# A change to a kernel

A Trainium2 kernel in raw Bass. Each change is traced through the code before it is run; then its result is given, and at the end why.

## The inputs

From the reference program:

~~~python
kernel_name = 'mk_conv_seq_d1_conv_nchw256_r4_8aa79f'
~~~

The reference program's inputs, by name, type and shape:

~~~text
x: float32 [16, 64, 16, 16]
L0_conv_norm1_g: float32 [64]
L0_conv_norm1_b: float32 [64]
L0_conv_in_w: float32 [192, 64]
L0_conv_in_b: float32 [192]
L0_conv_out_w: float32 [64, 64]
L0_conv_out_b: float32 [64]
L0_conv_proj_w: float32 [64, 64]
L0_conv_proj_b: float32 [64]
L0_conv_norm2_g: float32 [64]
L0_conv_norm2_b: float32 [64]
L0_conv_fc1_w: float32 [256, 64]
L0_conv_fc1_b: float32 [256]
L0_conv_fc2_w: float32 [64, 256]
L0_conv_fc2_b: float32 [64]
~~~

## The kernel

This version passes the check below. Parts that the changes do not touch are left out, as marked.

~~~python
from contextlib import ExitStack
import numpy as np
import concourse.bass as bass
from concourse import mybir
F32 = mybir.dt.float32
F32R = mybir.dt.float32r
ALU = mybir.AluOpType
ACT = mybir.ActivationFunctionType
AX = mybir.AxisListType
B, C, HH, WW = 16, 64, 16, 16
WIN, SHIFT = 8, 4
HEADS = 8
D = C // HEADS
HIDDEN = 4 * C
EPS = 1e-6
P = 128
TOK = HH * WW
TILES = B // 2
L = WIN * WIN
PAIRS = TOK // L
BLK = TOK // P
GRP = BLK * 2
M2 = HIDDEN // P
STEP = 2 * TOK
STEPS = TILES // 2
ALL = TILES * TOK
NV = 12
G1, B1, BQ, OUTB, PROJB, G2, B2, FC2B, FC1B = 0, 1, 2, 5, 6, 7, 8, 9, 10
NM = 12
EARLY = P + NM + NV + 3 * C
LATE = P + HIDDEN + M2 * C + 2 * P
def swin_block_kernel(nc, x_tok_d, x_ch_d, early_d, late_d, out_d):
    ctx = ExitStack()
    with ctx:
        def sb(name, shape, dtype=F32):
            return ctx.enter_context(nc.sbuf_tensor(name, shape, dtype))
        def bank(name):
            return ctx.enter_context(nc.psum_tensor(name, [P, 512], F32))
        def sem(name):
            return ctx.enter_context(nc.semaphore(name))
# ... lines 41 to 43 left out
        late = sb("late", [P, LATE])
        ident = early[:, 0:P]
        half_mask = early[:, P:P + 2]
        head_mask = early[:, P + 2:P + 2 + HEADS]
        row_mask = early[:, P + 10:P + 12]
        vec = early[:, P + NM:P + NM + NV]
        w_in_t = early[:, P + NM + NV:EARLY]
        perm_v = late[:, 0:P]
        w_fc1_t = late[:, P:P + HIDDEN]
        w_fc2_t = late[:, P + HIDDEN:P + HIDDEN + M2 * C]
        out_w_x = late[0:C, LATE - 2 * P:LATE - P]
        proj_w_t = late[0:C, LATE - P:LATE]
        w_qkv = sb("w_qkv", [P, 3, P])
        b_qkv = sb("b_qkv", [P, 4])
        w_out = sb("w_out", [P, 2, C])
        b_out = sb("b_out", [P, 1])
        w_fc1 = sb("w_fc1", [P, HIDDEN])
        w_fc1_r = sb("w_fc1_r", [P, 2, HIDDEN], F32R)
        b_fc1 = sb("b_fc1", [P, M2])
        stats1 = sb("stats1", [P, 2, GRP, 6])
        mv1 = sb("mv1", [P, 2, GRP, 2])
        var1 = sb("var1", [P, 2, GRP])
        rstd1 = sb("rstd1", [P, 2, GRP])
        stats2 = sb("stats2", [P, 2, GRP, 6])
        mv2 = sb("mv2", [P, 2, GRP, 2])
        var2 = sb("var2", [P, 2, GRP])
        rstd2 = sb("rstd2", [P, 2, GRP])
        minus_half = sb("minus_half", [P, GRP])
        xhat = sb("xhat", [P, 2, TOK])
        zhat = sb("zhat", [P, 2, TOK])
        xn = sb("xn", [P, 2, TOK])
        q_bd = sb("q_bd", [P, 2, PAIRS, P])
        k_ch = sb("k_ch", [P, 2, TOK])
        k_mask = sb("k_mask", [P, 2, PAIRS, HEADS, L])
        v_ch = sb("v_ch", [P, PAIRS, 2, L])
        v_z = sb("v_z", [P, 2, PAIRS, P])
        row_max = sb("row_max", [P, 2, HEADS], F32R)
        minus_ident = sb("minus_ident", [P, P], F32R)
# ... lines 82 to 94 left out
        ps_u = [bank("ps_u0"), bank("ps_u1")]
        ps_m0, ps_m1, ps_m2 = bank("ps_m0"), bank("ps_m1"), bank("ps_m2")
        ps_h = [ps_s[0], ps_s[1], ps_pt, ps_m0]
        ps_f = ps_u
        s_early, s_late = sem("s_early"), sem("s_late")
        s_xtok, s_xch = [sem(f"s_xtok{i}") for i in range(4)], sem("s_xch")
        s_ident = sem("s_ident")
        s_zero, s_wqkv, s_bps, s_bias, s_lps, s_latew = (
            sem("s_zero"), sem("s_wqkv"), sem("s_bps"), sem("s_bias"), sem("s_lps"), sem("s_latew"))
        s_st1, s_mv1, s_var1, s_rstd1, s_xhat, s_x1, s_xn = (
            sem("s_st1"), sem("s_mv1"), sem("s_var1"), sem("s_rstd1"), sem("s_xhat"), sem("s_x1"), sem("s_xn"))
        s_qk, s_qkch, s_kmask, s_v, s_vch, s_vt, s_vz = (
            sem("s_qk"), sem("s_qkch"), sem("s_kmask"), sem("s_v"), sem("s_vch"), sem("s_vt"), sem("s_vz"))
        s_scores, s_max, s_shifted, s_exp, s_sum, s_pt, s_ptsb, s_pv = (
            sem("s_scores"), sem("s_max"), sem("s_shifted"), sem("s_exp"), sem("s_sum"), sem("s_pt"),
            sem("s_ptsb"), sem("s_pv"))
# ... lines 111 to 113 left out
        s_st2, s_mv2, s_var2, s_rstd2, s_zhat, s_zt, s_z, s_zlow = (
            sem("s_st2"), sem("s_mv2"), sem("s_var2"), sem("s_rstd2"), sem("s_zhat"), sem("s_zt"), sem("s_z"),
            sem("s_zlow"))
        s_fc1, s_gelu, s_fc2, s_res = sem("s_fc1"), sem("s_gelu"), sem("s_fc2"), sem("s_res")
        s_out = [sem(f"s_out{s}") for s in range(STEPS)]
        XTOK = [(0, 1), (1, 2), (2, 4), (4, 8)]
        def xtok_load(k):
            return next(i for i, (a, b) in enumerate(XTOK) if a <= k < b)
        def tile_ok(k):
            return 0 <= k < TILES
# ... lines 124 to 139 left out
        def _(pe):
            def scores(k, b, p):
                if p == 0:
                    pe.wait_ge(s_kmask, k + 1)
                    pe.wait_ge(s_qkch, 3 * k + 3)
                if k * PAIRS + p >= 2:
                    pe.wait_ge(s_exp, k * PAIRS + p - 1)
                nc.tensor.matmul(ps_s[p % 2][:], q_bd[:, b, p, :],
                                 k_mask[:, b, p].rearrange("q h j -> q (h j)"),
                                 start=True, stop=True).then_inc(s_scores, 1)
            def shift_scores(k, b, p):
                if k * PAIRS + p == 0:
                    pe.wait_ge(s_ident, 1)
                pe.wait_ge(s_max, k * PAIRS + p + 1)
                nc.tensor.matmul(ps_s[p % 2][:], minus_ident[:],
                                 row_max[:, p % 2, :].unsqueeze(2).to_broadcast([P, HEADS, L]),
                                 start=False, stop=True, skip_group_check=True).then_inc(s_shifted, 1)
# ... lines 157 to 164 left out
            def weigh_values(k, b, p):
                pe.wait_ge(s_ptsb, k * PAIRS + p + 1)
                if p == 0:
                    pe.wait_ge(s_vz, 2 * k + 2)
                    if k >= 2:
                        pe.wait_ge(s_attn, k - 1)
                for hp in range(4):
                    ins = nc.tensor.matmul(ps_u[b][32 * hp:32 * hp + 32, p * P:(p + 1) * P],
                                           v_z[:, b, p, 32 * hp:32 * hp + 32],
                                           probs_t[:, p % 2, hp * P:(hp + 1) * P],
                                           start=True, stop=True, tile_position=(0, 32 * hp))
                ins.then_inc(s_pv, 1)
            def x_transpose(k, b):
                pe.wait_ge(s_xhat, k + 1)
                if k >= 1:
                    pe.wait_ge(s_vz, 2 * k)
                for n in range(BLK):
                    ins = nc.tensor.transpose(ps_m0[:, n * P:(n + 1) * P],
                                              xhat[:, b, n * P:(n + 1) * P], ident)
                ins.then_inc(s_x1, 1)
            def project_qk(k, b):
                pe.wait_ge(s_xn, k + 1)
                for i in range(2):
                    ins = nc.tensor.matmul(ps_m0[:, i * TOK:(i + 1) * TOK], w_qkv[:, i, :], xn[:, b, :],
                                           start=True, stop=True)
                ins.then_inc(s_qk, 1)
            def project_v(k, b):
                pe.wait_ge(s_qkch, 3 * k + 3)
                nc.tensor.matmul(ps_m0[:, 0:TOK], w_qkv[:, 2, :], xn[:, b, :],
                                 start=True, stop=True).then_inc(s_v, 1)
            def v_transpose(k, b):
                pe.wait_ge(s_vch, k + 1)
                if k == 0:
                    pe.wait_ge(s_late, 16)
                for p in range(PAIRS):
                    ins = nc.tensor.transpose(ps_m0[:, p * P:(p + 1) * P],
                                              v_ch[:, p].rearrange("q u j -> q (u j)"), perm_v)
                ins.then_inc(s_vt, 1)
            def recip_transpose(k, b):
                pe.wait_ge(s_recx, k + 1)
                if k >= 2:
                    pe.wait_ge(s_zlow, 2 * k - 2)
                for p in range(PAIRS):
                    ins = nc.tensor.transpose(
                        ps_m1[:, p * P:(p + 1) * P],
                        recip_x[:, p * HEADS:(p + 1) * HEADS, :].rearrange("q h e -> q (h e)"), ident)
                ins.then_inc(s_r, 1)
            def project_out(k, b):
                pe.wait_ge(s_attn, k + 1)
                if k == 0:
                    pe.wait_ge(s_latew, 3)
                if k >= 1:
                    pe.wait_ge(s_zhat, k)
                for w in range(2):
                    ins = nc.tensor.matmul(ps_m2[C * w:C * w + C, 0:TOK], w_out[:, w, :], attn[:, :, w, :],
                                           start=True, stop=True)
                ins.then_inc(s_proj, 1)
# ... lines 222 to 227 left out
            def z_transpose(k, b):
                pe.wait_ge(s_zhat, k + 1)
                pe.wait_ge(s_rsb, k + 1 + tile_ok(k + 1))
                for n in range(BLK):
                    ins = nc.tensor.transpose(ps_m1[:, n * P:(n + 1) * P],
                                              zhat[:, b, n * P:(n + 1) * P], ident)
                ins.then_inc(s_zt, 1)
            def fc1(s):
                pe.wait_ge(s_zlow, 4 * s + 4)
                if s == 0:
                    pe.wait_ge(s_latew, 7)
                for n in range(4):
                    w, m = n // M2, n % M2
                    if s >= 1:
# ... lines 242 to 257 left out
            def tile(t, b):
                last = t == TILES - 1
                for p in range(PAIRS):
                    nk, nb, np_ = (t, b, p + 1) if p + 1 < PAIRS else (t + 1, 1 - b, 0)
                    more = not (last and p == PAIRS - 1)
                    if more:
                        scores(nk, nb, np_)
                    transpose_probs(t, b, p)
                    if p >= 1:
                        weigh_values(t, b, p - 1)
                    elif tile_ok(t - 1):
                        weigh_values(t - 1, 1 - b, PAIRS - 1)
                    if p == 0:
                        if tile_ok(t + 1):
                            project_qk(t + 1, 1 - b)
                        if tile_ok(t - 1):
                            recip_transpose(t - 1, 1 - b)
                    if p == 1 and tile_ok(t + 1):
                        project_v(t + 1, 1 - b)
                    if p == 2:
                        if tile_ok(t + 1):
                            v_transpose(t + 1, 1 - b)
                        if tile_ok(t - 1):
                            project_out(t - 1, 1 - b)
                    if p == 3:
                        if tile_ok(t - 2):
                            z_transpose(t - 2, b)
                        if tile_ok(t + 2):
                            x_transpose(t + 2, b)
                        if tile_ok(t - 1):
                            y_transpose(t - 1, 1 - b)
                    if more:
                        shift_scores(nk, nb, np_)
            pe.wait_ge(s_early, 16)
            for i in range(3):
                for w in range(2):
                    ins = nc.tensor.matmul(ps_u[1][C * w:C * w + C, i:i + 1], w_in_t[0:C, i * C:(i + 1) * C],
                                           vec[0:C, B1:B1 + 1], start=True, stop=True)
            ins.then_inc(s_bps, 1)
            x_transpose(0, 0)
            pe.wait_ge(s_wqkv, 2)
            project_qk(0, 0)
            project_v(0, 0)
            pe.wait_ge(s_late, 16)
            pe.wait_ge(s_bias, 2)
            nc.tensor.matmul(ps_u[1][:, 0:C], out_w_x, proj_w_t[:, 0:C], start=True, stop=True)
            nc.tensor.matmul(ps_u[1][:, C:C + 1], proj_w_t, vec[0:C, OUTB:OUTB + 1],
                             start=True, stop=True)
            for m in range(M2):
                ins = nc.tensor.matmul(ps_u[1][:, C + 1 + m:C + 2 + m], w_fc1_t[0:C, m * P:(m + 1) * P],
                                       vec[0:C, B2:B2 + 1], start=True, stop=True)
            ins.then_inc(s_lps, 1)
            v_transpose(0, 0)
            scores(0, 0, 0)
            shift_scores(0, 0, 0)
            x_transpose(1, 1)
            for t in range(TILES):
                tile(t, t % 2)
            weigh_values(TILES - 1, 1, PAIRS - 1)
            fc1(0)
# ... lines 318 to 330 left out
        def _(dve):
            def bn_stats(k, b, groups, src, stats_b, s_st):
                for n in groups:
                    nc.vector.bn_stats(stats_b[:, b, n, :], src[:, n * C:(n + 1) * C]).then_inc(s_st, 1)
            def bn_aggr(k, b, stats_b, mv_b, s_st, s_mv):
                dve.wait_ge(s_st, GRP * k + GRP)
                for n in range(GRP):
                    ins = nc.vector.bn_aggr(mv_b[:, b, n, :], stats_b[:, b, n, :])
                ins.then_inc(s_mv, 1)
            def normalise(k, b, dst, src, mv_b, rstd_b, s_done):
                for n in range(GRP):
                    ins = nc.vector.tensor_scalar(dst[:, b, n * C:(n + 1) * C], src[:, n * C:(n + 1) * C],
                                                  mv_b[:, b, n, 0:1], rstd_b[:, b, n:n + 1],
                                                  op0=ALU.subtract, op1=ALU.mult)
                ins.then_inc(s_done, 1)
            def x_of(k):
                return x_tok[:, k * TOK:(k + 1) * TOK]
            def ln1_stats(k, b):
                dve.wait_ge(s_xtok[xtok_load(k)], 16)
                bn_stats(k, b, range(GRP), x_of(k), stats1, s_st1)
            def ln1_aggr(k, b):
                if k >= 2:
                    dve.wait_ge(s_rstd1, k - 1)
                bn_aggr(k, b, stats1, mv1, s_st1, s_mv1)
            def ln1_apply(k, b):
                dve.wait_ge(s_rstd1, k + 1)
                if k >= 2:
                    dve.wait_ge(s_x1, k - 1)
                normalise(k, b, xhat, x_of(k), mv1, rstd1, s_xhat)
            def ln2_stats(k, b):
                dve.wait_ge(s_yt, k + 1)
                bn_stats(k, b, range(GRP), ps_m2[:, 0:TOK], stats2, s_st2)
                bn_aggr(k, b, stats2, mv2, s_st2, s_mv2)
            def ln2_apply(k, b):
                dve.wait_ge(s_rstd2, k + 1)
                normalise(k, b, zhat, ps_m2[:, 0:TOK], mv2, rstd2, s_zhat)
            def z_low(k, b):
                for w in range(2):
                    dve.wait_ge(s_z, 2 * k + w + 1)
                    nc.vector.tensor_tensor(z_all[C:P, w, k * TOK:(k + 1) * TOK], ps_m1[w * C:(w + 1) * C, 0:TOK],
                                            z_all[0:C, w, k * TOK:(k + 1) * TOK],
                                            op=ALU.subtract).then_inc(s_zlow, 1)
            def find_max(k, b, p):
                dve.wait_ge(s_scores, k * PAIRS + p + 1)
                if k * PAIRS + p >= 2:
                    dve.wait_ge(s_shifted, k * PAIRS + p - 1)
                nc.vector.tensor_reduce(row_max[:, p % 2, :], ps_s[p % 2][:].rearrange("q (h j) -> q h j", h=HEADS),
                                        axis=AX.X, op=ALU.max).then_inc(s_max, 1)
            def sum_rows(k, b, p):
                dve.wait_ge(s_exp, k * PAIRS + p + 1)
                nc.vector.tensor_reduce(row_sum[:, b, p, :],
                                        probs[:, p % 2, :].rearrange("q (h j) -> q h j", h=HEADS),
                                        axis=AX.X, op=ALU.add).then_inc(s_sum, 1)
            def reciprocal(k, b):
                dve.wait_ge(s_sum, PAIRS * k + PAIRS)
                if k >= 1:
                    dve.wait_ge(s_recx, k)
                nc.vector.reciprocal(recip[:], row_sum[:, b].rearrange("q p h -> q (p h)")).then_inc(s_recip, 1)
            def normalise_attn(k, b):
                dve.wait_ge(s_pv, PAIRS * k + PAIRS)
                dve.wait_ge(s_rsb, k + 1)
                if k >= 1:
                    dve.wait_ge(s_proj, k)
                nc.vector.tensor_tensor(attn[:].rearrange("q p w i -> q (p w i)"), ps_u[b][:], recip_t[:],
                                        op=ALU.mult).then_inc(s_attn, 1)
            def residual(k, b):
                dve.wait_ge(s_proj, k + 1)
                if k == 0:
                    dve.wait_ge(s_xch, 16)
                    dve.wait_ge(s_latew, 5)
                nc.vector.scalar_tensor_tensor(y_all[:, k * TOK:(k + 1) * TOK], ps_m2[:, 0:TOK], b_out[:, 0:1],
                                               x_ch[:, k * TOK:(k + 1) * TOK],
                                               op0=ALU.add, op1=ALU.add).then_inc(s_y, 1)
            def finish(s):
                dve.wait_ge(s_fc2, s + 1)
                dve.wait_ge(s_y, 2 * s + 2)
                if s >= 2:
                    dve.wait_ge(s_out[s - 2], 16)
                nc.vector.scalar_tensor_tensor(result[:, s % 2, :], ps_f[s % 2][:], vec[:, FC2B:FC2B + 1],
                                               y_all[:, s * STEP:(s + 1) * STEP],
                                               op0=ALU.add, op1=ALU.add).then_inc(s_res, 1)
            def tile(t, b):
                last = t == TILES - 1
                for p in range(PAIRS):
                    if p + 1 < PAIRS:
                        find_max(t, b, p + 1)
                    elif not last:
                        find_max(t + 1, 1 - b, 0)
                    if p == 2 and tile_ok(t - 1):
                        normalise_attn(t - 1, 1 - b)
                    if p == 3 and tile_ok(t - 1):
                        residual(t - 1, 1 - b)
                    sum_rows(t, b, p)
                    if p == 0 and tile_ok(t - 2):
                        ln2_stats(t - 2, b)
                    if p == 1 and tile_ok(t - 2):
                        ln2_apply(t - 2, b)
                    if p == 0 and tile_ok(t - 3):
                        z_low(t - 3, 1 - b)
                    if p == 2 and tile_ok(t + 2):
                        ln1_apply(t + 2, b)
                    if p == 3:
                        if tile_ok(t + 3):
                            ln1_stats(t + 3, 1 - b)
                        reciprocal(t, b)
                        if tile_ok(t + 3):
                            ln1_aggr(t + 3, 1 - b)
            ln1_stats(0, 0)
            ln1_aggr(0, 0)
            dve.wait_ge(s_early, 16)
            for w in range(2):
                nc.vector.tensor_scalar(w_qkv[:, :, w * C:(w + 1) * C],
                                        w_in_t.rearrange("q (s e) -> q s e", s=3),
                                        vec[:, G1:G1 + 1], half_mask[:, w:w + 1],
                                        op0=ALU.mult, op1=ALU.mult).then_inc(s_wqkv, 1)
            ln1_apply(0, 0)
            dve.wait_ge(s_bps, 1)
            nc.vector.tensor_tensor(b_qkv[:, 0:3], ps_u[1][:, 0:3], vec[:, BQ:BQ + 3], op=ALU.add).then_inc(s_bias, 1)
            dve.wait_ge(s_bias, 1)
            nc.vector.tensor_scalar(b_qkv[:, 3:4], b_qkv[:, 0:1], float(D) ** -0.5, None,
                                    op0=ALU.mult).then_inc(s_bias, 1)
            nc.vector.tensor_scalar(minus_ident[:], ident, -1.0, None, op0=ALU.mult).then_inc(s_ident, 1)
            ln1_stats(1, 1)
            ln1_aggr(1, 1)
            dve.wait_ge(s_late, 16)
            nc.vector.tensor_scalar(w_fc1[:], w_fc1_t, vec[:, G2:G2 + 1], None, op0=ALU.mult).then_inc(s_latew, 1)
            ln1_apply(1, 1)
            dve.wait_ge(s_lps, 1)
            for w in range(2):
                nc.vector.tensor_scalar(w_out[:, w, :], ps_u[1][:, 0:C], row_mask[:, w:w + 1], None,
                                        op0=ALU.mult).then_inc(s_latew, 1)
            nc.vector.tensor_tensor(b_out[:], ps_u[1][:, C:C + 1], vec[:, PROJB:PROJB + 1],
                                    op=ALU.add).then_inc(s_latew, 1)
            nc.vector.tensor_tensor(b_fc1[:], ps_u[1][:, C + 1:C + 1 + M2], vec[:, FC1B:FC1B + M2],
                                    op=ALU.add).then_inc(s_latew, 1)
            find_max(0, 0, 0)
            dve.wait_ge(s_latew, 1)
            nc.vector.tensor_copy(w_fc1_r[:, 0, :], w_fc1[:]).then_inc(s_latew, 1)
            dve.wait_ge(s_latew, 6)
            nc.vector.tensor_tensor(w_fc1_r[:, 1, :], w_fc1[:], w_fc1_r[:, 0, :], op=ALU.subtract).then_inc(s_latew, 1)
            ln1_stats(2, 0)
            ln1_aggr(2, 0)
            for t in range(TILES):
                tile(t, t % 2)
            ln2_stats(TILES - 2, 0)
            z_low(TILES - 3, 1)
            normalise_attn(TILES - 1, 1)
            ln2_apply(TILES - 2, 0)
            residual(TILES - 1, 1)
            z_low(TILES - 2, 0)
            finish(0)
            ln2_stats(TILES - 1, 1)
            ln2_apply(TILES - 1, 1)
            z_low(TILES - 1, 1)
            for s in range(1, STEPS):
                finish(s)
        @block.scalar
        def _(act):
            def evacuate_xn(k, b):
                act.wait_ge(s_x1, k + 1)
                if k >= 2:
                    act.wait_ge(s_v, k - 1)
                nc.scalar.activation(xn[:, b, :], ps_m0[:, 0:TOK], ACT.Copy).then_inc(s_xn, 1)
            def evacuate_qk(k, b):
                act.wait_ge(s_qk, k + 1)
                if k >= 2:
                    act.wait_ge(s_scores, PAIRS * k - PAIRS)
                for w in range(2):
                    r = slice(C * w, C * w + C)
                    nc.scalar.activation(q_bd[r, b, :, w * L:(w + 1) * L],
                                         ps_m0[r, 0:TOK].rearrange("q (p i) -> q p i", p=PAIRS),
                                         ACT.Identity, bias=b_qkv[r, 3:4], scale=float(D) ** -0.5).then_inc(s_qkch, 1)
                if k >= 2:
                    act.wait_ge(s_kmask, k - 1)
                nc.scalar.activation(k_ch[:, b, :], ps_m0[:, TOK:2 * TOK], ACT.Identity,
                                     bias=b_qkv[:, 1:2]).then_inc(s_qkch, 1)
            def evacuate_v(k, b):
                act.wait_ge(s_v, k + 1)
                nc.scalar.activation(v_ch[:], ps_m0[:, 0:TOK].rearrange("q (p i) -> q p i", p=PAIRS)
                                     .unsqueeze(2).to_broadcast([P, PAIRS, 2, L]),
                                     ACT.Identity, bias=b_qkv[:, 2:3]).then_inc(s_vch, 1)
            def evacuate_vt(k, b):
                act.wait_ge(s_vt, k + 1)
                if k >= 2:
                    act.wait_ge(s_pv, PAIRS * k - PAIRS)
                for u in range(2):
                    r = slice(L * u, L * u + L)
                    c = slice(2 * D * u, 2 * D * u + 2 * D)
                    nc.scalar.activation(
                        v_z[r, b].rearrange("q p (a e) -> q (p a) e", e=4 * D)[:, :, c],
                        ps_m0[r, :].rearrange("q (b e) -> q b e", e=4 * D)[:, :, c],
                        ACT.Copy).then_inc(s_vz, 1)
            def exponentiate(k, b, p):
                act.wait_ge(s_shifted, k * PAIRS + p + 1)
                if k * PAIRS + p >= 2:
                    act.wait_ge(s_pt, k * PAIRS + p - 1)
                    act.wait_ge(s_sum, k * PAIRS + p - 1)
                nc.scalar.activation(probs[:, p % 2, :], ps_s[p % 2][:], ACT.Exp).then_inc(s_exp, 1)
            def evacuate_pt(k, b, p):
# ... lines 530 to 533 left out
            def evacuate_r(k, b):
                act.wait_ge(s_r, k + 1)
                if k >= 1:
                    act.wait_ge(s_attn, k)
                nc.scalar.activation(recip_t[:], ps_m1[:], ACT.Copy).then_inc(s_rsb, 1)
            def evacuate_z(k, b):
                act.wait_ge(s_zt, k + 1)
                for w in range(2):
                    nc.scalar.activation(z_all[0:C, w, k * TOK:(k + 1) * TOK], ps_m1[w * C:(w + 1) * C, 0:TOK],
                                         ACT.Copy).then_inc(s_z, 1)
# ... lines 544 to 550 left out
            def tile(t, b):
                last = t == TILES - 1
                for p in range(PAIRS):
                    evacuate_pt(t, b, p)
                    if p + 1 < PAIRS:
                        exponentiate(t, b, p + 1)
                    elif not last:
                        exponentiate(t + 1, 1 - b, 0)
                    if p == 0:
                        if tile_ok(t + 1):
                            evacuate_qk(t + 1, 1 - b)
                        if tile_ok(t - 1):
                            evacuate_r(t - 1, 1 - b)
                    if p == 1 and tile_ok(t + 1):
                        evacuate_v(t + 1, 1 - b)
                    if p == 2 and tile_ok(t + 1):
                        evacuate_vt(t + 1, 1 - b)
                    if p == 3:
                        if tile_ok(t - 2):
                            evacuate_z(t - 2, b)
                        if tile_ok(t + 2):
                            evacuate_xn(t + 2, b)
            act.dma_start(early[:], early_d).then_inc(s_early, 16)
            evacuate_xn(0, 0)
            act.wait_ge(s_bias, 2)
            act.wait_ge(s_zero, 3)
            evacuate_qk(0, 0)
            evacuate_v(0, 0)
            evacuate_vt(0, 0)
            exponentiate(0, 0, 0)
            evacuate_xn(1, 1)
            for t in range(TILES):
                tile(t, t % 2)
            act.wait_ge(s_latew, 5)
            evacuate_r(TILES - 1, 1)
            gelu(0)
            evacuate_z(TILES - 2, 0)
# ... lines 588 to 592 left out
        def _(pool):
# ... lines 594 to 604 left out
            def mask_k(k, b):
                pool.wait_ge(s_qkch, 3 * k + 3)
                if k == 0:
                    pool.wait_ge(s_early, 16)
                if k >= 2:
                    pool.wait_ge(s_scores, PAIRS * k - PAIRS)
                for h in range(HEADS):
                    ins = nc.gpsimd.tensor_scalar(k_mask[:, b, :, h, :],
                                                  k_ch[:, b, :].rearrange("q (p j) -> q p j", p=PAIRS),
                                                  head_mask[:, h:h + 1], 0.0, op0=ALU.mult, op1=ALU.add)
                ins.then_inc(s_kmask, 1)
            def expand_recip(k, b):
                pool.wait_ge(s_recip, k + 1)
# ... lines 618 to 621 left out
            def tile(t, b):
                if tile_ok(t - 1):
                    expand_recip(t - 1, 1 - b)
                if tile_ok(t + 2):
                    rstd_1(t + 2, b)
                if tile_ok(t - 2):
                    rstd_2(t - 2, b)
                if tile_ok(t + 1):
                    mask_k(t + 1, 1 - b)
# ... lines 631 to 642 left out
def kernel(**inputs):
# ... lines 644 to 651 left out
    ident = np.eye(P, dtype=f)
    masks = np.zeros((P, NM), f)
    masks[q, q // C] = 1
    masks[q, 2 + q % C // D] = 1
    masks[q, 10 + q // D % 2] = 1
    perm = ident.reshape(P, 2, HEADS, D).transpose(0, 2, 1, 3).reshape(P, P)
    def twice(v):
        return np.concatenate([v, v], 0)
    in_b = a["in_b"].reshape(3, C)
    vecs = np.stack([twice(a["norm1_g"]), twice(a["norm1_b"]), twice(in_b[0]), twice(in_b[1]), twice(in_b[2]),
                     twice(a["out_b"]), twice(a["proj_b"]), twice(a["norm2_g"]), twice(a["norm2_b"]),
                     twice(a["fc2_b"]), a["fc1_b"][:P], a["fc1_b"][P:]], 1)
    early = np.concatenate([ident, masks, vecs, twice(a["in_w"].T)], 1)
    out_w_x = a["out_w"].reshape(C, HEADS, 1, D).repeat(2, 2).reshape(C, P)
    proj_w_t = np.concatenate([a["proj_w"].T, a["proj_w"].T], 1)
    late = np.concatenate([perm, twice(a["fc1_w"].T),
                           a["fc2_w"].T.reshape(M2, P, C).transpose(1, 0, 2).reshape(P, M2 * C),
                           twice(out_w_x), twice(proj_w_t)], 1)
    nc = bacc.Bacc("TRN2", target_bir_lowering=False, num_devices=1)
    arrays, args = {}, []
    for name, v in (("x_tok_d", x_tok), ("x_ch_d", x_ch), ("early_d", early), ("late_d", late)):
        arrays[name] = np.ascontiguousarray(v)
        args.append(nc.dram_tensor(name, v.shape, mybir.dt.from_np(v.dtype), kind="ExternalInput").ap())
    args.append(nc.dram_tensor("out_d", (P, ALL), F32, kind="ExternalOutput").ap())
# ... lines 676 to 681 left out
~~~

## The check

Each version is built for the chip and then run in the instruction-level simulator with its race detector on. The run must end, and the outputs must be finite and agree with the reference within bounds. A version can fail by a data race, a semaphore race, a deadlock, NaN or inf, wrong values, a read of memory that it has not written, or a refusal by the build. The simulator fills memory that was never written with NaN and refuses most reads of bytes that still belong to an earlier tile.

## Change 1, to the kernel above

~~~diff
--- before.py
+++ after.py
@@ -24,11 +24,12 @@
 STEP = 2 * TOK
 STEPS = TILES // 2
 ALL = TILES * TOK
+MASK_SPLIT = 5
 NV = 12
-G1, B1, BQ, OUTB, PROJB, G2, B2, FC2B, FC1B = 0, 1, 2, 5, 6, 7, 8, 9, 10
+G1, B1, BQ, BV, OUTB, PROJB, G2, B2, FC2B, FC1B = 0, 1, 2, 4, 5, 6, 7, 8, 9, 10
 NM = 12
 EARLY = P + NM + NV + 3 * C
-LATE = P + HIDDEN + M2 * C + 2 * P
+LATE = HIDDEN + M2 * C + 3 * P
 def swin_block_kernel(nc, x_tok_d, x_ch_d, early_d, late_d, out_d):
     ctx = ExitStack()
     with ctx:
@@ -48,13 +49,15 @@
         row_mask = early[:, P + 10:P + 12]
         vec = early[:, P + NM:P + NM + NV]
         w_in_t = early[:, P + NM + NV:EARLY]
-        perm_v = late[:, 0:P]
-        w_fc1_t = late[:, P:P + HIDDEN]
-        w_fc2_t = late[:, P + HIDDEN:P + HIDDEN + M2 * C]
+        w_fc1_t = late[:, 0:HIDDEN]
+        w_fc2_t = late[:, HIDDEN:HIDDEN + M2 * C]
+        w_v_x = late[0:C, LATE - 3 * P:LATE - 2 * P]
         out_w_x = late[0:C, LATE - 2 * P:LATE - P]
         proj_w_t = late[0:C, LATE - P:LATE]
-        w_qkv = sb("w_qkv", [P, 3, P])
-        b_qkv = sb("b_qkv", [P, 4])
+        w_qk = sb("w_qk", [P, 2, P])
+        w_v = sb("w_v", [P, P])
+        b_qk = sb("b_qk", [P, 3])
+        b_v = sb("b_v", [P, 1])
         w_out = sb("w_out", [P, 2, C])
         b_out = sb("b_out", [P, 1])
         w_fc1 = sb("w_fc1", [P, HIDDEN])
@@ -75,7 +78,6 @@
         q_bd = sb("q_bd", [P, 2, PAIRS, P])
         k_ch = sb("k_ch", [P, 2, TOK])
         k_mask = sb("k_mask", [P, 2, PAIRS, HEADS, L])
-        v_ch = sb("v_ch", [P, PAIRS, 2, L])
         v_z = sb("v_z", [P, 2, PAIRS, P])
         row_max = sb("row_max", [P, 2, HEADS], F32R)
         minus_ident = sb("minus_ident", [P, P], F32R)
@@ -98,13 +100,14 @@
         ps_f = ps_u
         s_early, s_late = sem("s_early"), sem("s_late")
         s_xtok, s_xch = [sem(f"s_xtok{i}") for i in range(4)], sem("s_xch")
-        s_ident = sem("s_ident")
+        s_ident, s_kmask0, s_centred1, s_centred2 = (
+            sem("s_ident"), sem("s_kmask0"), sem("s_centred1"), sem("s_centred2"))
         s_zero, s_wqkv, s_bps, s_bias, s_lps, s_latew = (
             sem("s_zero"), sem("s_wqkv"), sem("s_bps"), sem("s_bias"), sem("s_lps"), sem("s_latew"))
         s_st1, s_mv1, s_var1, s_rstd1, s_xhat, s_x1, s_xn = (
             sem("s_st1"), sem("s_mv1"), sem("s_var1"), sem("s_rstd1"), sem("s_xhat"), sem("s_x1"), sem("s_xn"))
-        s_qk, s_qkch, s_kmask, s_v, s_vch, s_vt, s_vz = (
-            sem("s_qk"), sem("s_qkch"), sem("s_kmask"), sem("s_v"), sem("s_vch"), sem("s_vt"), sem("s_vz"))
+        s_qk, s_qkch, s_kmask, s_v, s_vz = (
+            sem("s_qk"), sem("s_qkch"), sem("s_kmask"), sem("s_v"), sem("s_vz"))
         s_scores, s_max, s_shifted, s_exp, s_sum, s_pt, s_ptsb, s_pv = (
             sem("s_scores"), sem("s_max"), sem("s_shifted"), sem("s_exp"), sem("s_sum"), sem("s_pt"),
             sem("s_ptsb"), sem("s_pv"))
@@ -141,6 +144,8 @@
             def scores(k, b, p):
                 if p == 0:
                     pe.wait_ge(s_kmask, k + 1)
+                    if k == 0:
+                        pe.wait_ge(s_kmask0, 1)
                     pe.wait_ge(s_qkch, 3 * k + 3)
                 if k * PAIRS + p >= 2:
                     pe.wait_ge(s_exp, k * PAIRS + p - 1)
@@ -165,7 +170,7 @@
             def weigh_values(k, b, p):
                 pe.wait_ge(s_ptsb, k * PAIRS + p + 1)
                 if p == 0:
-                    pe.wait_ge(s_vz, 2 * k + 2)
+                    pe.wait_ge(s_vz, 4 * k + 4)
                     if k >= 2:
                         pe.wait_ge(s_attn, k - 1)
                 for hp in range(4):
@@ -177,7 +182,7 @@
             def x_transpose(k, b):
                 pe.wait_ge(s_xhat, k + 1)
                 if k >= 1:
-                    pe.wait_ge(s_vz, 2 * k)
+                    pe.wait_ge(s_vz, 4 * k)
                 for n in range(BLK):
                     ins = nc.tensor.transpose(ps_m0[:, n * P:(n + 1) * P],
                                               xhat[:, b, n * P:(n + 1) * P], ident)
@@ -185,21 +190,15 @@
             def project_qk(k, b):
                 pe.wait_ge(s_xn, k + 1)
                 for i in range(2):
-                    ins = nc.tensor.matmul(ps_m0[:, i * TOK:(i + 1) * TOK], w_qkv[:, i, :], xn[:, b, :],
+                    ins = nc.tensor.matmul(ps_m0[:, i * TOK:(i + 1) * TOK], w_qk[:, i, :], xn[:, b, :],
                                            start=True, stop=True)
                 ins.then_inc(s_qk, 1)
             def project_v(k, b):
                 pe.wait_ge(s_qkch, 3 * k + 3)
-                nc.tensor.matmul(ps_m0[:, 0:TOK], w_qkv[:, 2, :], xn[:, b, :],
-                                 start=True, stop=True).then_inc(s_v, 1)
-            def v_transpose(k, b):
-                pe.wait_ge(s_vch, k + 1)
-                if k == 0:
-                    pe.wait_ge(s_late, 16)
-                for p in range(PAIRS):
-                    ins = nc.tensor.transpose(ps_m0[:, p * P:(p + 1) * P],
-                                              v_ch[:, p].rearrange("q u j -> q (u j)"), perm_v)
-                ins.then_inc(s_vt, 1)
+                for n in range(BLK):
+                    ins = nc.tensor.matmul(ps_m0[:, n * P:(n + 1) * P], xn[:, b, n * P:(n + 1) * P], w_v[:],
+                                           start=True, stop=True)
+                ins.then_inc(s_v, 1)
             def recip_transpose(k, b):
                 pe.wait_ge(s_recx, k + 1)
                 if k >= 2:
@@ -214,7 +213,7 @@
                 if k == 0:
                     pe.wait_ge(s_latew, 3)
                 if k >= 1:
-                    pe.wait_ge(s_zhat, k)
+                    pe.wait_ge(s_centred2, k)
                 for w in range(2):
                     ins = nc.tensor.matmul(ps_m2[C * w:C * w + C, 0:TOK], w_out[:, w, :], attn[:, :, w, :],
                                            start=True, stop=True)
@@ -235,7 +234,7 @@
             def fc1(s):
                 pe.wait_ge(s_zlow, 4 * s + 4)
                 if s == 0:
-                    pe.wait_ge(s_latew, 7)
+                    pe.wait_ge(s_latew, 8)
                 for n in range(4):
                     w, m = n // M2, n % M2
                     if s >= 1:
@@ -274,11 +273,8 @@
                             recip_transpose(t - 1, 1 - b)
                     if p == 1 and tile_ok(t + 1):
                         project_v(t + 1, 1 - b)
-                    if p == 2:
-                        if tile_ok(t + 1):
-                            v_transpose(t + 1, 1 - b)
-                        if tile_ok(t - 1):
-                            project_out(t - 1, 1 - b)
+                    if p == 2 and tile_ok(t - 1):
+                        project_out(t - 1, 1 - b)
                     if p == 3:
                         if tile_ok(t - 2):
                             z_transpose(t - 2, b)
@@ -289,28 +285,33 @@
                     if more:
                         shift_scores(nk, nb, np_)
             pe.wait_ge(s_early, 16)
-            for i in range(3):
+            for i in range(2):
                 for w in range(2):
                     ins = nc.tensor.matmul(ps_u[1][C * w:C * w + C, i:i + 1], w_in_t[0:C, i * C:(i + 1) * C],
                                            vec[0:C, B1:B1 + 1], start=True, stop=True)
             ins.then_inc(s_bps, 1)
             x_transpose(0, 0)
-            pe.wait_ge(s_wqkv, 2)
+            pe.wait_ge(s_wqkv, 4)
             project_qk(0, 0)
             project_v(0, 0)
+            scores(0, 0, 0)
             pe.wait_ge(s_late, 16)
             pe.wait_ge(s_bias, 2)
             nc.tensor.matmul(ps_u[1][:, 0:C], out_w_x, proj_w_t[:, 0:C], start=True, stop=True)
             nc.tensor.matmul(ps_u[1][:, C:C + 1], proj_w_t, vec[0:C, OUTB:OUTB + 1],
                              start=True, stop=True)
             for m in range(M2):
-                ins = nc.tensor.matmul(ps_u[1][:, C + 1 + m:C + 2 + m], w_fc1_t[0:C, m * P:(m + 1) * P],
-                                       vec[0:C, B2:B2 + 1], start=True, stop=True)
-            ins.then_inc(s_lps, 1)
-            v_transpose(0, 0)
-            scores(0, 0, 0)
+                nc.tensor.matmul(ps_u[1][:, C + 1 + m:C + 2 + m], w_fc1_t[0:C, m * P:(m + 1) * P],
+                                 vec[0:C, B2:B2 + 1], start=True, stop=True)
+            nc.tensor.matmul(ps_u[1][:, C + 3:C + 4], w_v_x, vec[0:C, B1:B1 + 1],
+                             start=True, stop=True).then_inc(s_lps, 1)
             shift_scores(0, 0, 0)
             x_transpose(1, 1)
+            pe.wait_ge(s_latew, 6)
+            for w in range(2):
+                ins = nc.tensor.matmul(ps_u[1][C * w:C * w + C, C + 4:C + 5], w_out[:, w, :], b_v[:],
+                                       start=True, stop=True)
+            ins.then_inc(s_lps, 1)
             for t in range(TILES):
                 tile(t, t % 2)
             weigh_values(TILES - 1, 1, PAIRS - 1)
@@ -337,12 +338,19 @@
                 for n in range(GRP):
                     ins = nc.vector.bn_aggr(mv_b[:, b, n, :], stats_b[:, b, n, :])
                 ins.then_inc(s_mv, 1)
-            def normalise(k, b, dst, src, mv_b, rstd_b, s_done):
-                for n in range(GRP):
-                    ins = nc.vector.tensor_scalar(dst[:, b, n * C:(n + 1) * C], src[:, n * C:(n + 1) * C],
-                                                  mv_b[:, b, n, 0:1], rstd_b[:, b, n:n + 1],
-                                                  op0=ALU.subtract, op1=ALU.mult)
-                ins.then_inc(s_done, 1)
+            def groups(ap):
+                return ap.rearrange("q (n c) -> q n c", n=GRP)
+            def centre(k, b, dst, src, mv_b, s_mv, s_done):
+                dve.wait_ge(s_mv, k + 1)
+                nc.vector.tensor_tensor(groups(dst[:, b, :]), groups(src),
+                                        mv_b[:, b, :, 0:1].to_broadcast([P, GRP, C]),
+                                        op=ALU.subtract).then_inc(s_done, 1)
+            def scale(k, b, dst, rstd_b, s_centred, s_rstd, s_done):
+                dve.wait_ge(s_centred, k + 1)
+                dve.wait_ge(s_rstd, k + 1)
+                nc.vector.tensor_tensor(groups(dst[:, b, :]), groups(dst[:, b, :]),
+                                        rstd_b[:, b, :].unsqueeze(2).to_broadcast([P, GRP, C]),
+                                        op=ALU.mult).then_inc(s_done, 1)
             def x_of(k):
                 return x_tok[:, k * TOK:(k + 1) * TOK]
             def ln1_stats(k, b):
@@ -352,18 +360,22 @@
                 if k >= 2:
                     dve.wait_ge(s_rstd1, k - 1)
                 bn_aggr(k, b, stats1, mv1, s_st1, s_mv1)
-            def ln1_apply(k, b):
-                dve.wait_ge(s_rstd1, k + 1)
+            def ln1_centre(k, b):
                 if k >= 2:
                     dve.wait_ge(s_x1, k - 1)
-                normalise(k, b, xhat, x_of(k), mv1, rstd1, s_xhat)
+                centre(k, b, xhat, x_of(k), mv1, s_mv1, s_centred1)
+            def ln1_scale(k, b):
+                scale(k, b, xhat, rstd1, s_centred1, s_rstd1, s_xhat)
             def ln2_stats(k, b):
                 dve.wait_ge(s_yt, k + 1)
                 bn_stats(k, b, range(GRP), ps_m2[:, 0:TOK], stats2, s_st2)
                 bn_aggr(k, b, stats2, mv2, s_st2, s_mv2)
-            def ln2_apply(k, b):
-                dve.wait_ge(s_rstd2, k + 1)
-                normalise(k, b, zhat, ps_m2[:, 0:TOK], mv2, rstd2, s_zhat)
+            def ln2_centre(k, b):
+                if k >= 2:
+                    dve.wait_ge(s_zt, k - 1)
+                centre(k, b, zhat, ps_m2[:, 0:TOK], mv2, s_mv2, s_centred2)
+            def ln2_scale(k, b):
+                scale(k, b, zhat, rstd2, s_centred2, s_rstd2, s_zhat)
             def z_low(k, b):
                 for w in range(2):
                     dve.wait_ge(s_z, 2 * k + w + 1)
@@ -397,7 +409,7 @@
                 dve.wait_ge(s_proj, k + 1)
                 if k == 0:
                     dve.wait_ge(s_xch, 16)
-                    dve.wait_ge(s_latew, 5)
+                    dve.wait_ge(s_latew, 9)
                 nc.vector.scalar_tensor_tensor(y_all[:, k * TOK:(k + 1) * TOK], ps_m2[:, 0:TOK], b_out[:, 0:1],
                                                x_ch[:, k * TOK:(k + 1) * TOK],
                                                op0=ALU.add, op1=ALU.add).then_inc(s_y, 1)
@@ -416,6 +428,8 @@
                         find_max(t, b, p + 1)
                     elif not last:
                         find_max(t + 1, 1 - b, 0)
+                    if p == 0 and tile_ok(t - 3):
+                        z_low(t - 3, 1 - b)
                     if p == 2 and tile_ok(t - 1):
                         normalise_attn(t - 1, 1 - b)
                     if p == 3 and tile_ok(t - 1):
@@ -423,64 +437,88 @@
                     sum_rows(t, b, p)
                     if p == 0 and tile_ok(t - 2):
                         ln2_stats(t - 2, b)
-                    if p == 1 and tile_ok(t - 2):
-                        ln2_apply(t - 2, b)
-                    if p == 0 and tile_ok(t - 3):
-                        z_low(t - 3, 1 - b)
+                    if p == 1:
+                        if tile_ok(t - 2):
+                            ln2_centre(t - 2, b)
+                        if tile_ok(t + 2):
+                            ln1_centre(t + 2, b)
+                        if tile_ok(t - 2):
+                            ln2_scale(t - 2, b)
                     if p == 2 and tile_ok(t + 2):
-                        ln1_apply(t + 2, b)
+                        ln1_scale(t + 2, b)
                     if p == 3:
                         if tile_ok(t + 3):
                             ln1_stats(t + 3, 1 - b)
                         reciprocal(t, b)
                         if tile_ok(t + 3):
                             ln1_aggr(t + 3, 1 - b)
+            def mask_k_first():
+                dve.wait_ge(s_qkch, 3)
+                for h in range(MASK_SPLIT):
+                    ins = nc.vector.tensor_scalar(k_mask[:, 0, :, h, :], k_ch[:, 0, :].rearrange("q (p j) -> q p j", p=PAIRS),
+                                                  head_mask[:, h:h + 1], None, op0=ALU.mult)
+                ins.then_inc(s_kmask0, 1)
             ln1_stats(0, 0)
             ln1_aggr(0, 0)
+            ln1_centre(0, 0)
             dve.wait_ge(s_early, 16)
             for w in range(2):
-                nc.vector.tensor_scalar(w_qkv[:, :, w * C:(w + 1) * C],
-                                        w_in_t.rearrange("q (s e) -> q s e", s=3),
+                nc.vector.tensor_scalar(w_qk[:, :, w * C:(w + 1) * C],
+                                        w_in_t[:, 0:2 * C].rearrange("q (s e) -> q s e", s=2),
                                         vec[:, G1:G1 + 1], half_mask[:, w:w + 1],
                                         op0=ALU.mult, op1=ALU.mult).then_inc(s_wqkv, 1)
-            ln1_apply(0, 0)
+            ln1_scale(0, 0)
+            for w in range(2):
+                nc.vector.tensor_scalar(w_v[:].rearrange("q (h w d) -> q h w d", w=2, d=D)[:, :, w, :],
+                                        w_in_t[:, 2 * C:3 * C].rearrange("q (h d) -> q h d", d=D),
+                                        vec[:, G1:G1 + 1], half_mask[:, w:w + 1],
+                                        op0=ALU.mult, op1=ALU.mult).then_inc(s_wqkv, 1)
             dve.wait_ge(s_bps, 1)
-            nc.vector.tensor_tensor(b_qkv[:, 0:3], ps_u[1][:, 0:3], vec[:, BQ:BQ + 3], op=ALU.add).then_inc(s_bias, 1)
+            nc.vector.tensor_tensor(b_qk[:, 0:2], ps_u[1][:, 0:2], vec[:, BQ:BQ + 2], op=ALU.add).then_inc(s_bias, 1)
             dve.wait_ge(s_bias, 1)
-            nc.vector.tensor_scalar(b_qkv[:, 3:4], b_qkv[:, 0:1], float(D) ** -0.5, None,
+            nc.vector.tensor_scalar(b_qk[:, 2:3], b_qk[:, 0:1], float(D) ** -0.5, None,
                                     op0=ALU.mult).then_inc(s_bias, 1)
             nc.vector.tensor_scalar(minus_ident[:], ident, -1.0, None, op0=ALU.mult).then_inc(s_ident, 1)
             ln1_stats(1, 1)
             ln1_aggr(1, 1)
+            ln1_centre(1, 1)
+            mask_k_first()
+            ln1_scale(1, 1)
+            find_max(0, 0, 0)
             dve.wait_ge(s_late, 16)
             nc.vector.tensor_scalar(w_fc1[:], w_fc1_t, vec[:, G2:G2 + 1], None, op0=ALU.mult).then_inc(s_latew, 1)
-            ln1_apply(1, 1)
             dve.wait_ge(s_lps, 1)
             for w in range(2):
                 nc.vector.tensor_scalar(w_out[:, w, :], ps_u[1][:, 0:C], row_mask[:, w:w + 1], None,
                                         op0=ALU.mult).then_inc(s_latew, 1)
+            nc.vector.tensor_tensor(b_fc1[:], ps_u[1][:, C + 1:C + 1 + M2], vec[:, FC1B:FC1B + M2],
+                                    op=ALU.add).then_inc(s_latew, 1)
             nc.vector.tensor_tensor(b_out[:], ps_u[1][:, C:C + 1], vec[:, PROJB:PROJB + 1],
                                     op=ALU.add).then_inc(s_latew, 1)
-            nc.vector.tensor_tensor(b_fc1[:], ps_u[1][:, C + 1:C + 1 + M2], vec[:, FC1B:FC1B + M2],
+            nc.vector.tensor_tensor(b_v[:], ps_u[1][:, C + 3:C + 4], vec[:, BV:BV + 1],
                                     op=ALU.add).then_inc(s_latew, 1)
-            find_max(0, 0, 0)
             dve.wait_ge(s_latew, 1)
             nc.vector.tensor_copy(w_fc1_r[:, 0, :], w_fc1[:]).then_inc(s_latew, 1)
-            dve.wait_ge(s_latew, 6)
+            dve.wait_ge(s_latew, 7)
             nc.vector.tensor_tensor(w_fc1_r[:, 1, :], w_fc1[:], w_fc1_r[:, 0, :], op=ALU.subtract).then_inc(s_latew, 1)
+            dve.wait_ge(s_latew, 5)
+            dve.wait_ge(s_lps, 2)
+            nc.vector.tensor_tensor(b_out[:], b_out[:], ps_u[1][:, C + 4:C + 5], op=ALU.add).then_inc(s_latew, 1)
             ln1_stats(2, 0)
             ln1_aggr(2, 0)
             for t in range(TILES):
                 tile(t, t % 2)
+            z_low(TILES - 3, 1)
             ln2_stats(TILES - 2, 0)
-            z_low(TILES - 3, 1)
+            ln2_centre(TILES - 2, 0)
             normalise_attn(TILES - 1, 1)
-            ln2_apply(TILES - 2, 0)
+            ln2_scale(TILES - 2, 0)
             residual(TILES - 1, 1)
             z_low(TILES - 2, 0)
             finish(0)
             ln2_stats(TILES - 1, 1)
-            ln2_apply(TILES - 1, 1)
+            ln2_centre(TILES - 1, 1)
+            ln2_scale(TILES - 1, 1)
             z_low(TILES - 1, 1)
             for s in range(1, STEPS):
                 finish(s)
@@ -499,27 +537,22 @@
                     r = slice(C * w, C * w + C)
                     nc.scalar.activation(q_bd[r, b, :, w * L:(w + 1) * L],
                                          ps_m0[r, 0:TOK].rearrange("q (p i) -> q p i", p=PAIRS),
-                                         ACT.Identity, bias=b_qkv[r, 3:4], scale=float(D) ** -0.5).then_inc(s_qkch, 1)
+                                         ACT.Identity, bias=b_qk[r, 2:3], scale=float(D) ** -0.5).then_inc(s_qkch, 1)
                 if k >= 2:
                     act.wait_ge(s_kmask, k - 1)
                 nc.scalar.activation(k_ch[:, b, :], ps_m0[:, TOK:2 * TOK], ACT.Identity,
-                                     bias=b_qkv[:, 1:2]).then_inc(s_qkch, 1)
+                                     bias=b_qk[:, 1:2]).then_inc(s_qkch, 1)
             def evacuate_v(k, b):
                 act.wait_ge(s_v, k + 1)
-                nc.scalar.activation(v_ch[:], ps_m0[:, 0:TOK].rearrange("q (p i) -> q p i", p=PAIRS)
-                                     .unsqueeze(2).to_broadcast([P, PAIRS, 2, L]),
-                                     ACT.Identity, bias=b_qkv[:, 2:3]).then_inc(s_vch, 1)
-            def evacuate_vt(k, b):
-                act.wait_ge(s_vt, k + 1)
                 if k >= 2:
                     act.wait_ge(s_pv, PAIRS * k - PAIRS)
-                for u in range(2):
-                    r = slice(L * u, L * u + L)
-                    c = slice(2 * D * u, 2 * D * u + 2 * D)
-                    nc.scalar.activation(
-                        v_z[r, b].rearrange("q p (a e) -> q (p a) e", e=4 * D)[:, :, c],
-                        ps_m0[r, :].rearrange("q (b e) -> q b e", e=4 * D)[:, :, c],
-                        ACT.Copy).then_inc(s_vz, 1)
+                for r in range(2):
+                    for u in range(2):
+                        c = slice(2 * D * u, 2 * D * u + 2 * D)
+                        nc.scalar.activation(
+                            v_z[L * u:L * u + L, b].rearrange("q (n r) (a e) -> q r n a e", r=2, e=4 * D)[:, r, :, :, c],
+                            ps_m0[L * r:L * r + L, 0:TOK].rearrange("q (n a e) -> q n a e", n=BLK, e=4 * D)[:, :, :, c],
+                            ACT.Copy).then_inc(s_vz, 1)
             def exponentiate(k, b, p):
                 act.wait_ge(s_shifted, k * PAIRS + p + 1)
                 if k * PAIRS + p >= 2:
@@ -563,8 +596,6 @@
                             evacuate_r(t - 1, 1 - b)
                     if p == 1 and tile_ok(t + 1):
                         evacuate_v(t + 1, 1 - b)
-                    if p == 2 and tile_ok(t + 1):
-                        evacuate_vt(t + 1, 1 - b)
                     if p == 3:
                         if tile_ok(t - 2):
                             evacuate_z(t - 2, b)
@@ -576,12 +607,11 @@
             act.wait_ge(s_zero, 3)
             evacuate_qk(0, 0)
             evacuate_v(0, 0)
-            evacuate_vt(0, 0)
             exponentiate(0, 0, 0)
             evacuate_xn(1, 1)
             for t in range(TILES):
                 tile(t, t % 2)
-            act.wait_ge(s_latew, 5)
+            act.wait_ge(s_latew, 4)
             evacuate_r(TILES - 1, 1)
             gelu(0)
             evacuate_z(TILES - 2, 0)
@@ -608,7 +638,7 @@
                     pool.wait_ge(s_early, 16)
                 if k >= 2:
                     pool.wait_ge(s_scores, PAIRS * k - PAIRS)
-                for h in range(HEADS):
+                for h in range(MASK_SPLIT if k == 0 else 0, HEADS):
                     ins = nc.gpsimd.tensor_scalar(k_mask[:, b, :, h, :],
                                                   k_ch[:, b, :].rearrange("q (p j) -> q p j", p=PAIRS),
                                                   head_mask[:, h:h + 1], 0.0, op0=ALU.mult, op1=ALU.add)
@@ -654,19 +684,20 @@
     masks[q, q // C] = 1
     masks[q, 2 + q % C // D] = 1
     masks[q, 10 + q // D % 2] = 1
-    perm = ident.reshape(P, 2, HEADS, D).transpose(0, 2, 1, 3).reshape(P, P)
+    def heads_twice(v):
+        return v.reshape(-1, HEADS, 1, D).repeat(2, 2).reshape(-1, P)
     def twice(v):
         return np.concatenate([v, v], 0)
     in_b = a["in_b"].reshape(3, C)
-    vecs = np.stack([twice(a["norm1_g"]), twice(a["norm1_b"]), twice(in_b[0]), twice(in_b[1]), twice(in_b[2]),
+    vecs = np.stack([twice(a["norm1_g"]), twice(a["norm1_b"]), twice(in_b[0]), twice(in_b[1]), heads_twice(in_b[2])[0],
                      twice(a["out_b"]), twice(a["proj_b"]), twice(a["norm2_g"]), twice(a["norm2_b"]),
                      twice(a["fc2_b"]), a["fc1_b"][:P], a["fc1_b"][P:]], 1)
     early = np.concatenate([ident, masks, vecs, twice(a["in_w"].T)], 1)
-    out_w_x = a["out_w"].reshape(C, HEADS, 1, D).repeat(2, 2).reshape(C, P)
     proj_w_t = np.concatenate([a["proj_w"].T, a["proj_w"].T], 1)
-    late = np.concatenate([perm, twice(a["fc1_w"].T),
+    late = np.concatenate([twice(a["fc1_w"].T),
                            a["fc2_w"].T.reshape(M2, P, C).transpose(1, 0, 2).reshape(P, M2 * C),
-                           twice(out_w_x), twice(proj_w_t)], 1)
+                           twice(heads_twice(a["in_w"][2 * C:].T)), twice(heads_twice(a["out_w"])),
+                           twice(proj_w_t)], 1)
     nc = bacc.Bacc("TRN2", target_bir_lowering=False, num_devices=1)
     arrays, args = {}, []
     for name, v in (("x_tok_d", x_tok), ("x_ch_d", x_ch), ("early_d", early), ("late_d", late)):
~~~

### Trace

1. Hunks in order.
 - Constants: `MASK_SPLIT = 5`, `BV = 4`, `LATE = HIDDEN + M2*C + 3*P`.
 - Views and buffers: `perm_v` and `v_ch` go; `w_v_x`, `w_qk`, `w_v`, `b_qk`, `b_v` come.
 - Semaphores: `s_vch` and `s_vt` go; `s_kmask0`, `s_centred1`, `s_centred2` come.
 - PE: `scores` also waits `s_kmask0`; `s_vz` counts 4 per tile; `project_v` emits tokens on partitions in ps_m0; `project_out` waits `s_centred2`; the prologue is reordered, with new columns C+3 and C+4 of ps_u[1].
 - DVE: `normalise` splits into `centre` and `scale`; `z_low` moves earlier; `mask_k_first` is added; `s_latew` is renumbered.
 - ACT: `evacuate_v` writes `v_z` directly. Pool: `mask_k` starts at h=5 for k=0. Host: `heads_twice`, late layout.

2. Late layout. The fc1 block is 0..255, fc2 is 256..383, and LATE is 768, so `w_v_x` is 384..511, `out_w_x` 512..639, `proj_w_t` 640..767. The host concatenates fc1, fc2, in_w V, out_w, proj in that order. `heads_twice(in_w[2C:].T)` is [64,128] in (h w d) order. The vecs column 4 is `heads_twice(in_b[2])[0]`, 128 long, matching `BV`. The ten names meet ten values.

3. Is the new V layout right? `w_v[(w' c),(h w d)]` is nonzero only for w'=w through `half_mask`. The matmul with `xn[:, b, n*P:(n+1)*P]` stationary gives ps_m0[token, n*128+(h w d)], where partition 64r+j is window p=2n+r. The old code put head parity u on rows 64u and columns 16u..16u+15 of each 32-block. The new copy has destination `(n r)` with r picked, shape [64,2,4,16], and a source on rows 64r of the same shape. For r=1,u=0 it takes rows 64..127 into rows 0..63 of windows 1 and 3, as required. Three free dims are used on both sides, and the starts are 0 or 64. `evacuate_z` already moves 64 to 0 on ACT; r=0,u=1 is the mirror of it. The zero gaps written by Pool cover the same untouched columns, and ACT passes `s_zero` 3 before this. The layout agrees.

4. The V bias is no longer added to V. Softmax rows sum to one, so it must reach the output as a constant. `b_v` = w_v_x.T·norm1_b + in_b V, in (h w d). Then `w_out[:, w, :]`.T·`b_v` lands on partitions 64w..64w+63 at column C+4, and `b_out` adds it. `row_mask` takes one w copy only, so the value is not doubled. The constant is complete.

5. `s_latew` counts, all from DVE: w_fc1 1, w_out 2 and 3, b_fc1 4, b_out 5, b_v 6, w_fc1_r copy 7, subtract 8, final b_out 9. The waits are project_out 3, ACT gelu 4 (b_fc1), PE's b_v matmul 6, DVE's w_fc1_r copy 1, DVE subtract 7, DVE's final b_out 5, fc1 8, residual 9. Each names the right producer.

6. ps_u[1] conflicts. PE fills columns 0..1 and signals `s_bps`; DVE reads them and raises `s_bias`; PE waits 2 before writing 0..C+3. Columns C+1 and C+2 serve b_fc1, and C+3 is separate. DVE reads after `s_lps` 1. Could the C+4 matmul hit DVE reads of the bank? PE waits `s_latew` 6, after the last of the five. DVE's final prologue read waits `s_lps` 2. The next PE writer is weigh_values(1,1,0), which depends through scores, max and exp on find_max(1,1,0), issued on DVE's FIFO after that read. No overlap is visible.

7. Prologue progress. DVE: stats 0, centre 0, w_qk, scale 0, w_v (`s_wqkv` 4), bias, stats 1, centre 1, then `mask_k_first` waits `s_qkch` 3. PE has x_transpose(0), then `s_wqkv` 4, then project_qk; ACT needs `s_bias` 2, already raised by DVE. So `s_qkch` reaches 3 without needing anything later on DVE. scale(1) needs rstd 1, whose mv precedes the mask. find_max(0) needs scores(0), which needs `s_kmask0` and Pool's `s_kmask`. PE then does the late matmuls and waits `s_max` 1 in shift_scores; find_max stands before DVE's `s_lps` wait. x_transpose(1) needs `s_xhat` 2, issued before find_max, and `s_vz` 4 from evacuate_v(0). Then `s_latew` 6 and `s_lps` 2 alternate one way. There is no cycle.

8. The split mask. DVE writes h 0..4, Pool h 5..7: disjoint bytes. Who protects k_ch[:,0] from evacuate_qk(2,0)? `s_kmask` 1 covers only Pool's read. But the same routine first waits `s_scores` 4, and scores(0) waited `s_kmask0` 1, so DVE's read is over. mask_k(2) also waits `s_scores` 4. DVE had passed `s_early` before reading head_mask. That closes the missing count.

9. ps_m0 chain. For k=3: xn copy, `s_qk`, three `s_qkch`, project_v, then four copies raising `s_vz` to 16; x_transpose(4) waits 16. weigh_values(3) waits 16. evacuate_v(3) waits `s_pv` 8, which is weigh_values(1,·,3), issued in PE's tile 2 at p=0, before project_v(3) at p=1. At the last, k=7, it waits 24, met at tile 6 p=0. `s_v` still rises once per tile, so evacuate_xn is right.

10. centre and scale. Shapes are [P,4,64], with the mean [P,4,1] broadcast and rstd [P,4] unsqueezed. RAW on DVE is covered by `s_mv` and `s_centred` waits; scale is in place over identical addresses. xhat reuse waits `s_x1` k-1; zhat reuse waits `s_zt` k-1. ln1_aggr(k) overwriting mv1 follows scale(k-2), which waited centre(k-2). ln2_stats(k) overwriting mv2 follows scale(k-2), which waited `s_rstd2` k-1, so Pool's read is done. rstd1 for k is computed after `s_mv1` k+1, and aggr(k) follows scale(k-2) in DVE's queue; the inside of rstd is left out.

11. Does releasing ps_m2 at `s_centred2` come too early? stats2 and centre are the last ps_m2 readers of tile k, and scale touches only zhat. project_out(t-1) waits `s_centred2` t-1, i.e. centre(t-2), issued at DVE tile t p=1, ahead of normalise_attn(t-1), which project_out needs anyway. z_transpose waits `s_zhat`, raised by scale.

12. Moved z_low at tile t p=0 waits evacuate_z(t-3), issued in ACT tile t-1 p=3 after exponentiate(t,0). That needs find_max(t,0), already issued, and `s_sum` 4t-1, which is sum_rows(t-1,2). Nothing needed is the delayed sum_rows(t,0). recip_transpose(t-1) then gets `s_zlow` 2t-4.

13. Epilogue: z_low(5) has `s_z` 12 from tile 7; centre(6) needs `s_zt` 5, centre(7) `s_zt` 6, both issued by tile 7. centre(6) precedes normalise_attn(7), so project_out(7)'s `s_centred2` 7 is met. PE, Pool and ACT tails, and fc1, gelu, kernel, rstd, y_transpose, are partly left out; no printed line contradicts them.

14. Weighing. No fault was reached. The riskiest new access is ACT's overwrite of k_ch[:,0] after DVE's partial mask read, closed by `act.wait_ge(s_scores, PAIRS * k - PAIRS)` together with `pe.wait_ge(s_kmask0, 1)`. The next is the C+4 column, closed by `pe.wait_ge(s_latew, 6)`. The forecast is that the version passes.

Verdict before the run: it passes the check (chance of passing: 89 in 100).

### Result

The version passed the check.

## Why change 1 passed

A near version failed with a data race:

~~~text
PsumBankConflict: PSUM bank conflict (core 0): DVE READ(ps_u1) and the earlier PE WRITE(ps_u1) both use PSUM bank 4, partitions 0-31, and nothing orders them: the earlier instruction is PE instruction #20 and engine DVE is only synchronized with PE instructions through #16.
Prior Instruction I-106 :  PE Matmult wait:S[s_latew]>=5 out=[dt.float32@ps_u1_set+68:[[512, 64], [1, 1]]] in=[dt.float32@b_v_set:[[1, 128], [1, 1]], dt.float32@w_out_set:[[128, 128], [1, 64]]] start_tensor_calc=True stop_tensor_calc=True tile_size=(128, 64) tile_position=(0, 0) 
[cut]
~~~

From that version to this one:

~~~diff
--- before.py
+++ after.py
@@ -235,5 +235,5 @@
                 pe.wait_ge(s_zlow, 4 * s + 4)
                 if s == 0:
-                    pe.wait_ge(s_latew, 7)
+                    pe.wait_ge(s_latew, 8)
                 for n in range(4):
                     w, m = n // M2, n % M2
@@ -308,5 +308,5 @@
             shift_scores(0, 0, 0)
             x_transpose(1, 1)
-            pe.wait_ge(s_latew, 5)
+            pe.wait_ge(s_latew, 6)
             for w in range(2):
                 ins = nc.tensor.matmul(ps_u[1][C * w:C * w + C, C + 4:C + 5], w_out[:, w, :], b_v[:],
@@ -494,13 +494,13 @@
             nc.vector.tensor_tensor(b_fc1[:], ps_u[1][:, C + 1:C + 1 + M2], vec[:, FC1B:FC1B + M2],
                                     op=ALU.add).then_inc(s_latew, 1)
+            nc.vector.tensor_tensor(b_out[:], ps_u[1][:, C:C + 1], vec[:, PROJB:PROJB + 1],
+                                    op=ALU.add).then_inc(s_latew, 1)
             nc.vector.tensor_tensor(b_v[:], ps_u[1][:, C + 3:C + 4], vec[:, BV:BV + 1],
                                     op=ALU.add).then_inc(s_latew, 1)
             dve.wait_ge(s_latew, 1)
             nc.vector.tensor_copy(w_fc1_r[:, 0, :], w_fc1[:]).then_inc(s_latew, 1)
-            dve.wait_ge(s_latew, 6)
+            dve.wait_ge(s_latew, 7)
             nc.vector.tensor_tensor(w_fc1_r[:, 1, :], w_fc1[:], w_fc1_r[:, 0, :], op=ALU.subtract).then_inc(s_latew, 1)
-            nc.vector.tensor_tensor(b_out[:], ps_u[1][:, C:C + 1], vec[:, PROJB:PROJB + 1],
-                                    op=ALU.add).then_inc(s_latew, 1)
-            dve.wait_ge(s_latew, 8)
+            dve.wait_ge(s_latew, 5)
             dve.wait_ge(s_lps, 2)
             nc.vector.tensor_tensor(b_out[:], b_out[:], ps_u[1][:, C + 4:C + 5], op=ALU.add).then_inc(s_latew, 1)
~~~

The bank of `ps_u[1]` is the tightest place. The added `b_v` matmuls write column C+4 of the bank from which DVE evacuates columns 0 to C+3 just before, and only a wait keeps the two apart. The skill's PSUM page decides the case: two engines in one bank and 32-partition quadrant collide even at disjoint columns.

In this version all five DVE reads (two `w_out`, `b_fc1`, `b_out`, `b_v`) come first. The `b_v` read raises `s_latew` to 6, and PE waits `pe.wait_ge(s_latew, 6)`. DVE's last prologue read of the bank waits `dve.wait_ge(s_lps, 2)`.

The near version read column C for `b_out` after the `w_fc1_r` subtract, while PE waited only for 5, the `b_v` increment. Nothing ordered that read with the matmul. The message fits. Counting PE's prologue, 4 bias, 2 transpose, 2 + 2 projections, 1 scores and 5 late matmuls make 16, the one raising `s_lps` to 1. Then come one shift and two transposes, so #20 is the w=0 matmul, writing offset 68 = C+4. The DVE side is cut from the message; by elimination it is the `b_out` read, the only read of the bank that neither PE's wait for 5 nor DVE's wait for `s_lps` 2 orders with that matmul.

The trace in hindsight. The forecast was right. Step 6 decided it: "PE waits `s_latew` 6, after the last of the five", with step 5 giving the counts. Step 14 ranked the `k_ch` overwrite above column C+4, though the near run shows the bank is where a slip was caught; both were closed by the right lines. Step 3's zero gaps, step 10's inside of rstd and step 13's tails rested on left-out lines; the pass settles them for the simulator only, and no run on a chip is shown.

To carry over. When a prologue adds a late matmul into a PSUM bank that another engine is still evacuating, count every read of that bank in the matmul's quadrants, whatever its column, and check that the matmul's wait covers the last one in issue order that does not itself wait for the matmul.
